# A change to a kernel

A Trainium2 kernel in raw Bass. Each change is traced through the code before it is run; then its result is given, and at the end why.

## The inputs

From the reference program:

~~~python
kernel_name = 'mk_vit_tower_d2_tok_img768_r4_1c9512'
~~~

The reference program's inputs, by name, type and shape:

~~~text
x: float32 [16, 3, 96, 96]
L0_tok_W_proj: float32 [192, 768]
L0_tok_b_proj: float32 [192]
L0_attn_gamma: float32 [192]
L0_attn_beta: float32 [192]
L0_attn_w_qkv: float32 [192, 2304]
L0_attn_w_out: float32 [768, 192]
L0_attn_b_out: float32 [192]
L0_ffn_w_in: float32 [1024, 192]
L0_ffn_g_in: float32 [192]
L0_ffn_w_out: float32 [192, 512]
L0_ffn_g_out: float32 [512]
L1_attn_qkv_weight: float32 [576, 192]
L1_attn_q_bias: float32 [192]
L1_attn_v_bias: float32 [192]
L1_attn_proj_weight: float32 [192, 192]
L1_attn_proj_bias: float32 [192]
L1_attn_ttt_lr_weight: float32 [12, 1, 192]
L1_attn_ttt_lr_bias: float32 [12, 1]
L1_attn_ttt_norm_weight: float32 [12, 16]
L1_attn_ttt_norm_bias: float32 [12, 16]
L1_attn_W1: float32 [12, 16, 16]
L1_attn_b1: float32 [12, 1, 16]
L1_ffn_gate_w: float32 [8, 192]
L1_ffn_w13: float32 [8, 1024, 192]
L1_ffn_w2: float32 [8, 192, 512]
L1_ffn_norm_w: float32 [8, 192]
~~~

## The kernel

This version passes the check below. Parts that the changes do not touch are left out, as marked.

~~~python
import math
from contextlib import ExitStack
import numpy as np
import concourse.bass as bass
from concourse import mybir
F32, BF16, F16, U32 = mybir.dt.float32, mybir.dt.bfloat16, mybir.dt.float16, mybir.dt.uint32
ALU, ACT, AX = mybir.AluOpType, mybir.ActivationFunctionType, mybir.AxisListType
B, NP, D = 16, 36, 192
T = B * NP
CPP = 768
KC = CPP // 128
NT = -(-T // 128)
HF = D // 2
AH, AD = 12, 64
HP = AH // 2
PAIRS = B // 2
FH = 512
TH, TD = 12, 16
G3 = 3
TT = -(-B // G3)
TR = G3 * NP
E, CAP = 8, int(math.ceil(1.25 * 2 * T / 8))
SH = CAP // 2
PARTS = ((0, 0), (0, 1), (1, 0))
MAGIC = 12582912.0
ROWS = {}
# ... lines 27 to 31 left out
NROW = _at
def rows_of(i):
    return min(128, T - 128 * i)
def tower(nc, d, out):
    ctx = ExitStack()
    with ctx:
        def sb(name, shape, dt=F32):
            return ctx.enter_context(nc.sbuf_tensor(name, shape, dt))
        def sem(name):
            return ctx.enter_context(nc.semaphore(name))
        bank = [ctx.enter_context(nc.psum_tensor(f"bank{i}", [128, 512], F32)) for i in range(8)]
        v_scr = nc.dram_tensor("v_scratch", (T, AH * 2 * AD), F16).ap()
        V_W, K_W, WQKV_W = B * HP * 128, HP * B * 72, 2 * 3 * AH * AD
# ... lines 45 to 54 left out
        w13p, w2p = [], []
# ... lines 56 to 84 left out
        P = carve(at, 3, 432)
        P16 = carve(at, 2, 2, 432, dt=F16)
        PT = carve(at, 2, 2, 768, rows=72, dt=F16)
# ... lines 88 to 96 left out
        CZ = carve(at, TT, 2 * D + TH, rows=TR)
        XH = carve(at, TT, D, rows=TR)
        GG = carve(at, TT, D, rows=TR)
        o_sq = at[0]
        SQ = carve(at, TT, D, rows=TR)
# ... lines 102 to 105 left out
        KM_N, PAD = 2 * G3 * 2 * (HF + 1), 32
        KM_W = (KM_N + PAD) // 2
# ... lines 108 to 114 left out
        W_N = 2 * 2 * G3 * HF
# ... lines 116 to 119 left out
        def weight_parts(n, rows=HF):
            nonlocal o_w7
            v = arenaK[0:rows, o_w7:o_w7 + 2 * n].bitcast(F16).rearrange("p (x j n) -> p x j n", x=2, j=2)
            o_w7 += 2 * n
            return v
# ... lines 125 to 153 left out
        def row(name, r=128):
            o, n = ROWS[name]
            return rows[0:r, o:o + n]
# ... lines 157 to 167 left out
        stage_a, stage2 = sb("stage_a", [128, 4 * FH]), sb("stage2", [128, 4, D])
        stage13 = stage_a[0:HF, :].rearrange("p (j n) -> p j n", j=2)
# ... lines 170 to 194 left out
        kw = sb("kw", [128, NT])
        free = [sem(f"bank{i}_evacuated") for i in range(8)]
        full = [sem(f"bank{i}_filled") for i in range(8)]
        dve_s, act_s, pool_s = sem("dve_step"), sem("act_step"), sem("pool_step")
        ln_arg, ln_pow, ln_x = sem("ln_arg"), sem("ln_pow"), sem("ln_x")
        ld = {}
        def loaded(name):
            if name not in ld:
                ld[name] = sem(f"loaded_{name}")
            return ld[name]
        zeroed, idb_made = sem("zeroed"), sem("identity_bf16")
        v_stored, vbd_loaded = sem("v_stored"), [sem(f"v_of_pair{p}_loaded") for p in range(PAIRS)]
        exped, rinved, normed, hbias = sem("exped"), sem("rinved"), sem("normed"), sem("hbias")
        x_round, q_ready, yg_done, sq_done, arg2, pow2, y_round, yi_done = (sem(n) for n in (
            "xi_rounded", "xi_quantised", "y_times_g", "ysq_done", "y_arg", "y_pow", "y_rounded", "yi_quantised"))
        wq_part, wq_sum, wq_done = sem("weight_sums"), sem("weights_rounded"), sem("weights_quantised")
        bdw1_done = sem("bdw1_done")
        split_hi, split_lo = sem("expert_hi"), sem("expert_lo")
        x_hi, x_lo, wv_hi, wv_lo, wqk_hi, wqk_lo, wo_hi, wo_lo = (sem(n) for n in (
            "patch_hi", "patch_lo", "wv_hi", "wv_lo", "wqk_hi", "wqk_lo", "wo_hi", "wo_lo"))
        xn_hi, xn_lo, q_hi, k_hi, v_hi, p_hi, p_lo, ao_hi = (sem(n) for n in (
            "xn_hi", "xn_lo", "q_hi", "k_hi", "v_hi", "p_hi", "p_lo", "ao_hi"))
        tt_sq, tt_var, tt_sqrt, tt_sig, tt_g, tt_ghi, tt_glo = (sem(n) for n in (
            "ttt_square", "ttt_var", "ttt_sqrt", "ttt_sigmoid", "ttt_grad", "ttt_grad_hi", "ttt_grad_lo"))
        tw_hi, tw_lo, x1_hi, k1_hi, km_hi, km_lo, q1_hi = (sem(n) for n in (
            "ttt_weight_hi", "ttt_weight_lo", "ttt_x_hi", "ttt_k_hi", "ttt_k_masked_hi", "ttt_k_masked_lo", "ttt_q_hi"))
        w_hi, w_lo, z_copied, sq_lo, e_done, o_done, o_hi, o_lo = (sem(n) for n in (
            "ttt_w_hi", "ttt_w_lo", "ttt_z_copied", "ttt_zsq_lo", "ttt_rstd_spread",
            "ttt_out", "ttt_out_hi", "ttt_out_lo"))
        mk_done, pos_done, lam, ex1, cw_done, xs_f, xs_hi, xs_done = (sem(n) for n in (
            "mask_done", "pos_done", "logit_gap", "gap_exp", "cw_done", "xs_scaled", "xs_hi", "xs_lo"))
        oh_done, oht_done, z_done, acth, act_done, yp_done, moe_combined = (sem(n) for n in (
            "onehot", "onehotT", "z_split", "act_hi", "act_lo", "y_split", "moe_combined"))
        fin, stored = sem("output_ready"), sem("output_stored")
        use, count = {}, [0] * 8
        ring = [0, list(range(8))]
        def plan(*key, at=None):
            if at is None:
                at = ring[1][ring[0] % len(ring[1])]
                ring[0] += 1
            use[key] = (at, count[at])
            count[at] += 1
# ... lines 237 to 243 left out
        for hp in range(HP):
# ... lines 245 to 248 left out
            for n in range(2):
                plan("q", hp, n)
        for s in range(PAIRS + 3):
            if s < PAIRS:
                plan("S", s)
# ... lines 254 to 262 left out
        FFN_ORDER = [("xiT", 0), ("xiT", 1), ("xiT", 2), ("gate", 0), ("gate", 1), ("xiT", 3), ("xiT", 4)] + [
# ... lines 264 to 311 left out
        def at_bank(*key):
            return bank[use[key][0]]
        def claim(eng, *key):
            b, n = use[key]
            if n:
                eng.wait_ge(free[b], n)
            return bank[b]
        def wait_full(eng, *key):
            b, n = use[key]
            eng.wait_ge(full[b], n + 1)
            return bank[b]
        def wait_evac(eng, *key):
            b, n = use[key]
            eng.wait_ge(free[b], n + 1)
        def fills(ins, *key):
            ins.then_inc(full[use[key][0]], 1)
        def frees(ins, *key):
            ins.then_inc(free[use[key][0]], 1)
        class Steps:
            def __init__(self, eng, s):
                self.eng, self.s, self.n = eng, s, 0
            def do(self, ins):
                ins.then_inc(self.s, 1)
                self.n += 1
            def settle(self):
                if self.n:
                    self.eng.wait_ge(self.s, self.n)
            def then(self, ins):
                self.do(ins)
                self.settle()
        def split_high(act, e):
            if e == 0:
                wait_full(act, "PV", PAIRS - 1)
            act.wait_ge(loaded("e13"), 16 * (e + 1))
            act.wait_ge(loaded("e2"), 16 * (e + 1))
            nc.scalar.activation(w13p[e][:, 0], stage13, ACT.Copy).then_inc(split_hi, 1)
            nc.scalar.activation(w2p[e][:, 0], stage2[:], ACT.Copy).then_inc(split_hi, 1)
        def split_low(pool, e):
            pool.wait_ge(split_hi, 2 * e + 2)
            nc.gpsimd.tensor_tensor(w13p[e][:, 1], stage13, w13p[e][:, 0], ALU.subtract).then_inc(split_lo, 1)
            nc.gpsimd.tensor_tensor(w2p[e][:, 1], stage2[:], w2p[e][:, 0], ALU.subtract).then_inc(split_lo, 1)
        block = ctx.enter_context(nc.Block())
        @block.sync
        def _(sp):
            def load(dst, name, src=None):
                sp.dma_start(dst, d[name] if src is None else src).then_inc(loaded(name), 16)
            for k in range(KC):
                sp.dma_start(xraw[:, k, :], d["xT"][:, k, :]).then_inc(loaded(f"x{k}"), 16)
                sp.dma_start(wpraw[:, k, :], d["wpT"][:, k, :]).then_inc(loaded(f"x{k}"), 16)
            load(rows[:], "rows", d["rows"].partition_broadcast(128))
            load(idf[:], "idf")
            load(cols[:], "cols")
            load(idh[:], "idh")
            for name, o in (("wv", 2 * AH * AD), ("wk", AH * AD), ("wq", 0)):
                load(wqkvraw[:, :, o:o + AH * AD], name, d["wqkv"][:, :, o:o + AH * AD])
            load(stage13, "w_in")
            load(stage2[:], "w_out2")
            for name, t in [("tri", tri), ("iota", iota), ("iota8", iota8), ("slot", slot),
                            ("bmask", bmask), ("hsel", hsel), ("bd", bd), ("nw", nw), ("wvT", wb[:, :, D:2 * D]),
                            ("wkn", wkn), ("w1s", w1s), ("wpj", wpj), ("gateT", gateT)]:
                load(t if name == "wvT" else t[:], name)
            load(wa[:], "wa")
            load(wb[:, :, 2 * D:], "lrT")
            for i in range(NT):
                r = rows_of(i)
                wait_evac(sp, "v", i, 0)
                wait_evac(sp, "v", i, 1)
                sp.dma_start(v_scr[128 * i:128 * i + r, :], v_sb[0:r, i].rearrange("p h c x -> p (h c x)")).then_inc(v_stored, 16)
            sp.wait_ge(v_stored, 16 * NT)
            sp.wait_ge(zeroed, 2)
            src = v_scr.rearrange("(b k) (h y n) -> y k b h n", k=NP, h=HP, y=2)
            for b in range(B):
                for y_ in range(2):
                    sp.dma_start(Vbd[NP * y_:NP * y_ + NP, b, :, y_].rearrange("p h c x -> p h (c x)"),
                                 src[y_, :, b]).then_inc(vbd_loaded[b // 2], 16)
            sp.wait_ge(wq_done, 2)
            load(woraw, "woT")
            for e in range(E):
                if e == 0:
                    sp.wait_ge(wo_lo, 1)
                if e:
                    sp.wait_ge(split_lo, 2 * e)
                    sp.wait_ge(split_hi, 2 * e)
                sp.dma_start(stage13, d["w13"][:, e]).then_inc(loaded("e13"), 16)
                sp.dma_start(stage2[:], d["w2"][:, e]).then_inc(loaded("e2"), 16)
            for i in range(NT):
                r = rows_of(i)
                sp.wait_ge(fin, i + 1)
                sp.dma_start(out[128 * i:128 * i + r, :], h[0:r, i, :]).then_inc(stored, 16)
            sp.wait_ge(stored, 16 * NT)
        @block.tensor
        def _(pe):
            mm, tr = nc.tensor.matmul, nc.tensor.transpose
            for i in range(NT):
# ... lines 406 to 416 left out
            def x_transposed(key, ln, tiles=range(NT)):
                pe.wait_ge(loaded("idf"), 16)
                for i in tiles:
                    r = rows_of(i)
                    bk = claim(pe, key, i)
                    pe.wait_ge(ln_x, NT * ln + i + 1)
                    for j in range(2):
                        ins = tr(bk[0:HF, 128 * j:128 * j + r], xc[0:r, i, HF * j:HF * j + HF], idf[0:r, 0:r])
                    fills(ins, key, i)
# ... lines 426 to 458 left out
            def output_projection(i):
                pe.wait_ge(wo_lo, 1)
                r = rows_of(i)
                wait_evac(pe, "PV", min(PAIRS - 1, (128 * (i + 1) - 1) // 72))
                bk = claim(pe, "wo", i)
                for hp in range(HP):
                    for n, (a_, w_) in enumerate(PARTS):
                        ins = mm(bk[0:r, 0:D], aoT[:, a_, hp, 128 * i:128 * i + r], woT[:, w_, hp, :],
                                 start=hp + n == 0, stop=hp == HP - 1 and n == 2)
                fills(ins, "wo", i)
# ... lines 469 to 503 left out
            def xi_transposed(i):
                r = rows_of(i)
                bk = claim(pe, "xiT", i)
                pe.wait_ge(q_ready, i + 1)
                bv = bk[0:HF, :].bitcast(BF16)
                for j in range(2):
                    ins = tr(bv[:, 128 * j:128 * j + r], xi[0:r, i, HF * j:HF * j + HF], idb[0:r, 0:r])
                fills(ins, "xiT", i)
            def gate_up(i):
                r = rows_of(i)
                pe.wait_ge(wq_done, 2)
                wait_evac(pe, "xiT", i)
                for key, o in (("gate", FH), ("up", 0)):
                    bk = claim(pe, key, i)
                    for j in range(2):
                        ins = mm(bk[0:r, :], xiT[:, j, 128 * i:128 * i + r], wiq[:, j, o:o + FH], start=j == 0, stop=j == 1)
                    fills(ins, key, i)
# ... lines 521 to 629 left out
            def logits(i):
                r = rows_of(i)
                wait_evac(pe, "x2T", i)
                bk = at_bank("logits")
                for j in range(2):
                    ins = mm(bk[0:r, E * i:E * i + E], xnT[:, j, 128 * i:128 * i + r], gateT[:, j, :], start=j == 0, stop=j == 1)
                if i == NT - 1:
                    fills(ins, "logits")
# ... lines 638 to 676 left out
                                     oh[0:r, e % 2, i, :], start=i == 0 and x == 0, stop=i == NT - 1 and x == 1)
                for s in range(2):
                    for i in range(NT):
                        r = rows_of(i)
                        ins = mm(bk[0:SH, 2 * CAP + 2 * s:2 * CAP + 2 * s + 2], oh[0:r, e % 2, i, SH * s:SH * s + SH],
                                 cwp[0:r, i, e, :], start=i == 0, stop=i == NT - 1)
                fills(ins, "z", e)
            def up_gate(e):
                pe.wait_ge(z_done, e + 1)
                pe.wait_ge(split_hi, 2 * e + 2)
                pe.wait_ge(split_lo, 2 * e + 2)
                for rnd in range(2):
                    for key, o in (("g", 0), ("u", FH)):
                        bk = claim(pe, key, e, rnd)
                        for m in range(2):
                            f = o + 128 * (2 * rnd + m)
                            n = 0
                            for wx, zx in ((0, 0), (0, 1), (1, 0)):
                                for j in range(2):
                                    ins = mm(bk[:, CAP * m:CAP * m + CAP], w13p[e][:, wx, j, f:f + 128], zp[:, zx, j, :],
                                             start=n == 0, stop=n == 5)
                                    n += 1
                        fills(ins, key, e, rnd)
            def down(e):
                pe.wait_ge(act_done, e + 1)
                bk = claim(pe, "y", e)
                for s in range(2):
                    n = 0
                    for m in range(4):
                        for wx, ax in ((0, 0), (0, 1), (1, 0)):
                            ins = mm(bk[0:SH, D * s:D * s + D], actp[:, ax, m, SH * s:SH * s + SH], w2p[e][:, wx, m, :],
                                     start=n == 0, stop=n == 11)
                            n += 1
                fills(ins, "y", e)
# ... lines 711 to 734 left out
        def _(dve):
            st_ = Steps(dve, dve_s)
            v = nc.vector
            def stats(i, A, c, second=None):
                r = rows_of(i)
                st_.then(v.bn_stats(st[0:r, i, :], h[0:r, i, :]))
                st_.then(v.bn_aggr(mv[0:r, i, :], st[0:r, i, :]))
                if second:
                    st_.do(v.tensor_scalar(arg[0:r, NT + i:NT + i + 1], mv[0:r, i, 1:2], *second, ALU.mult, ALU.add))
                v.tensor_scalar(arg[0:r, i:i + 1], mv[0:r, i, 1:2], A, c, ALU.mult, ALU.add).then_inc(ln_arg, 1)
            def normalise(n, i, last=True):
                r = rows_of(i)
                dve.wait_ge(ln_pow, n)
                ins = v.tensor_scalar(xc[0:r, i, :], h[0:r, i, :], mv[0:r, i, 0:1], rs[0:r, i:i + 1], ALU.subtract, ALU.mult)
                if last:
                    ins.then_inc(ln_x, 1)
                return ins
# ... lines 752 to 773 left out
            dve.wait_ge(loaded("w_out2"), 16)
            v.tensor_reduce(wsum[0:HF, 0:1], stage13[:, :, :], AX.XY, ALU.add, apply_absolute_value=True).then_inc(wq_part, 1)
            v.tensor_reduce(wsum[:, 1:2], stage2[:, :, :], AX.XY, ALU.add, apply_absolute_value=True).then_inc(wq_part, 1)
            for i in range(NT):
                r = rows_of(i)
# ... lines 779 to 792 left out
            for hp in range(HP):
                if hp == 2:
                    st_.then(v.tensor_scalar(stage2[:], stage2[:], sw[:, 1:2], 1.0, ALU.mult, ALU.min))
                    v.tensor_scalar(stage2[:], stage2[:], -1.0, MAGIC, ALU.max, ALU.add).then_inc(wq_sum, 1)
                if hp == 3:
                    st_.then(v.tensor_scalar(stage13[:], stage13[:], sw[0:HF, 0:1], 1.0, ALU.mult, ALU.min))
                if hp == 4:
                    v.tensor_scalar(stage13[:], stage13[:], -1.0, MAGIC, ALU.max, ALU.add).then_inc(wq_sum, 1)
                for n in range(2):
                    bk = wait_full(dve, "k", hp, n)
# ... lines 803 to 845 left out
            def residual(i):
                r = rows_of(i)
                bk = wait_full(dve, "wo", i)
                frees(v.tensor_tensor(h[0:r, i, :], bk[0:r, 0:D], h[0:r, i, :], ALU.add), "wo", i)
                wait_evac(dve, "wo", i)
                stats(i, 1.0 + 1e-6, 1e-11)
            dve.wait_ge(hbias, 1)
            for s in range(PAIRS + 3):
# ... lines 854 to 875 left out
                if 0 <= p < PAIRS:
                    bk = wait_full(dve, "PT", p, 1)
                    if p >= 2:
                        wait_full(dve, "PV", p - 2)
                    frees(v.tensor_copy(PT[:, p % 2, 1, :], bk[0:72, :].bitcast(F16)[:, 0:768]), "PT", p, 1)
                p = s - 3
                if 0 <= p < PAIRS:
                    bk = wait_full(dve, "PV", p)
                    dve.wait_ge(ao_hi, p + 1)
                    o = slice(72 * p, 72 * p + 72)
# ... lines 886 to 966 left out
            def heads(ap, n):
                return ap[:, n * NH3:(n + 1) * NH3]
            def flat(x, n):
                return x[:, 3 * n:3 * n + 3, :].rearrange("p t (h c) -> p (t h) c", c=TD)
            def bc(ap):
                return ap.unsqueeze(2).broadcast_to([TR, NH3, TD])
# ... lines 973 to 989 left out
            def linear(n):
                for t in range(3 * n, 3 * n + 3):
                    bk = wait_full(dve, "B", t)
                    frees(v.tensor_tensor(CZ[:, t, :], bk[0:TR, 0:2 * D + TH], rowb[:, :], ALU.add), "B", t)
                for t in range(3 * n, 3 * n + 3):
                    bk = wait_full(dve, "A", t)
                    dve.wait_ge(k1_hi, t + 1)
                    if t >= 3:
                        dve.wait_ge(km_lo, t - 2)
                    frees(v.tensor_tensor(K16[:, t % 3, 1, :], bk[0:TR, 0:D], K16[:, t % 3, 0, :], ALU.subtract), "A", t)
            def w_step(t):
                for j in range(2):
                    bk = wait_full(dve, "gW", t, j)
                    if t >= 2 and j == 0:
                        dve.wait_ge(w_lo, t - 1)
                    frees(v.tensor_tensor(Wt[:, t % 2, j, :].rearrange("p (g n) -> p g n", g=G3),
                                          bk[0:HF + 1, 0:G3 * HF].rearrange("p (g n) -> p g n", g=G3),
                                          bd[:, :].unsqueeze(1).broadcast_to([HF + 1, G3, HF]), ALU.mult), "gW", t, j)
            def q_low():
                for jo in range(2):
                    for m in range(2):
                        bk = wait_full(dve, "Q", jo, m)
                        dve.wait_ge(q1_hi, 2 * jo + m + 1)
                        o = slice(288 * m, 288 * m + 288)
                        frees(v.scalar_tensor_tensor(out=q16[0:HF, 1, jo, o], in0=bk[0:HF, 0:288], scalar=cols[:, 8 + jo:9 + jo],
                                                     in1=q16[0:HF, 0, jo, o], op0=ALU.add, op1=ALU.subtract), "Q", jo, m)
            def rstd_spread(n):
                wait_evac(dve, "var", 3 * n + 2)
                r_ = rstd(n, 2 + n + 1)
                e_ = E16[:, 3 * n:3 * n + 3]
                rb = r_.rearrange("p (t h) -> p t h", h=TH).unsqueeze(3).broadcast_to([TR, 3, TH, TD])
                st_.then(v.tensor_copy(e_[:, :, 0, :].rearrange("p t (h c) -> p t h c", c=TD), rb))
                v.tensor_tensor(e_[:, :, 1, :].rearrange("p t (h c) -> p t h c", c=TD), rb,
                                e_[:, :, 0, :].rearrange("p t (h c) -> p t h c", c=TD), ALU.subtract).then_inc(e_done, 1)
# ... lines 1024 to 1097 left out
            for i in range(NT):
                r = rows_of(i)
                bk = wait_full(dve, "proj", i)
                frees(v.tensor_tensor(h[0:r, i, :], bk[0:r, 0:D], h[0:r, i, :], ALU.add), "proj", i)
                wait_evac(dve, "proj", i)
                stats(i, 1.0, 1e-5, (1.0 + 0.25e-6, 0.25e-11))
                if i >= 1:
# ... lines 1105 to 1163 left out
            def onehots(e):
                if e >= 2:
                    wait_full(dve, "z", e - 2)
                for i in range(NT):
                    r = rows_of(i)
                    ins = v.tensor_scalar(oh[0:r, e % 2, i, :], iota[0:r, :], posf[0:r, i, e:e + 1], None, ALU.is_equal)
                    if i < NT - 1:
                        st_.do(ins)
                ins.then_inc(oh_done, 1)
            def onehots_t(e):
                wait_evac(dve, "posb", e, 0)
                wait_evac(dve, "posb", e, 1)
                if e >= 2:
                    dve.wait_ge(moe_combined, e - 1)
                st_.do(v.tensor_scalar(ohT[:, e % 2, 0, :], posb[:, :], slot[:, 0:1], None, ALU.is_equal))
                v.tensor_scalar(ohT[:, e % 2, 1, :], posb[:, :], slot[:, 1:2], None, ALU.is_equal).then_inc(oht_done, 1)
            def z_split(e):
                wait_evac(dve, "z", e)
                if e >= 1:
                    wait_full(dve, "u", e - 1, 1)
                st_.then(v.tensor_copy(zp[:, 0], zf[:, :, :]))
                v.tensor_tensor(zp[:, 1], zf[:, :, :], zp[:, 0], ALU.subtract).then_inc(z_done, 1)
                st_.then(v.tensor_tensor(cws[:, e % 2, :], cwx[:, e % 2, :, 0], cwx[:, e % 2, :, 1], ALU.add))
# ... lines 1187 to 1229 left out
        def _(act):
            st_ = Steps(act, act_s)
            a = nc.scalar.activation
            def table(function):
                act.wait_ge(pool_s, 1)
                st_.then(a(warm[:, :], half_[:, 0:1], function, scale=-1.0))
# ... lines 1236 to 1262 left out
            for hp in range(HP):
                if hp == 4:
                    act.wait_ge(wq_sum, 1)
                    a(w2q[:], stage2[:], ACT.Identity, bias=nmagic[:, 0:1]).then_inc(wq_done, 1)
                for n in range(2):
                    bk = wait_full(act, "k", hp, n)
# ... lines 1269 to 1273 left out
                for n in range(2):
                    bk = wait_full(act, "q", hp, n)
                    a(qT[:, 0, hp, 288 * n:288 * n + 288], bk[:, 0:288], ACT.Copy, scale=AD ** -0.5).then_inc(q_hi, 1)
            act.wait_ge(wq_sum, 2)
            a(wiq[:], stage13[:], ACT.Identity, bias=nmagic[0:HF, 0:1]).then_inc(wq_done, 1)
            for s in range(PAIRS + 3):
                if s < PAIRS:
                    wait_evac(act, "S", s)
                    a(P[:, s % 3, :], P[:, s % 3, :], ACT.Exp).then_inc(exped, 1)
                p = s - 2
                if 0 <= p < PAIRS:
                    if p >= 2:
                        wait_full(act, "PV", p - 2)
                    bk = wait_full(act, "PT", p, 0)
                    frees(a(PT[:, p % 2, 0, :], bk[0:72, :].bitcast(F16)[:, 0:768], ACT.Copy), "PT", p, 0)
                p = s - 1
                if 0 <= p < PAIRS:
                    act.wait_ge(normed, p + 1)
                    if p >= 2:
                        wait_full(act, "PT", p - 2, 0)
                    a(P16[:, p % 2, 0, :], P[:, p % 3, :], ACT.Copy).then_inc(p_hi, 1)
                p = s - 3
                if 0 <= p < PAIRS:
                    bk = wait_full(act, "PV", p)
                    a(aoT[:, 0, :, 72 * p:72 * p + 72], bk[:, 0:432].rearrange("p (h q) -> p h q", h=HP),
                      ACT.Copy).then_inc(ao_hi, 1)
                if s == 4:
                    act.wait_ge(loaded("woT"), 16)
                    a(woT[:, 0], woraw, ACT.Copy).then_inc(wo_hi, 1)
            split_high(act, 0)
            table(ACT.Silu)
            for name in ("wa", "wpj"):
                act.wait_ge(loaded(name), 16)
            a(wa16[:, 0], wa[:, :, :], ACT.Copy).then_inc(tw_hi, 1)
            a(wpj16[:, 0], wpj[:, :, :], ACT.Copy).then_inc(tw_hi, 1)
            def xi_quantised(tiles):
                for i in tiles:
                    r = rows_of(i)
                    act.wait_ge(x_round, i + 1)
                    a(xi[0:r, i, :], xc[0:r, i, :], ACT.Identity, bias=nmagic[0:r, 0:1]).then_inc(q_ready, 1)
                for i in tiles:
                    r = rows_of(i)
                    bk = wait_full(act, "xiT", i)
                    frees(a(xiT[:, :, 128 * i:128 * i + r],
                            bk[0:HF, :].bitcast(BF16)[:, 0:256].rearrange("p (j n) -> p j n", j=2)[:, :, 0:r], ACT.Copy), "xiT", i)
            xi_quantised(range(3))
            for s in range(NT + 3):
                if s < NT:
                    i, r = s, rows_of(s)
                    bk = wait_full(act, "gate", i)
                    frees(a(sg[0:r, i % 4, :], bk[0:r, :], ACT.Silu, scale=c1[0:r, i:i + 1]), "gate", i)
                if s == 0:
                    xi_quantised(range(3, NT))
# ... lines 1327 to 1357 left out
            def k_high(t):
                bk = wait_full(act, "A", t)
                if t >= 3:
                    act.wait_ge(km_hi, t - 2)
                a(K16[:, t % 3, 0, :], bk[0:TR, 0:D], ACT.Copy).then_inc(k1_hi, 1)
            def z_square(n):
                wait_evac(act, "B", 3 * n + 2)
                a(SQ[:, 3 * n:3 * n + 3, :], CZ[:, 3 * n:3 * n + 3, D:2 * D], ACT.Square).then_inc(tt_sq, 1)
            def rates(n):
                a(sig[:, 3 * n:3 * n + 3, :], CZ[:, 3 * n:3 * n + 3, 2 * D:], ACT.Sigmoid).then_inc(tt_sig, 1)
            def roots(k):
                n = k % 2
                if k < 2:
                    act.wait_ge(tt_var, k + 1)
                else:
                    for t in range(3 * n, 3 * n + 3):
                        wait_evac(act, "var", t)
                a(hv[1][:, n * 36:n * 36 + 36], hv[0][:, n * 36:n * 36 + 36], ACT.Sqrt).then_inc(tt_sqrt, 1)
            def gradient_high(n):
                act.wait_ge(tt_g, n + 1)
                a(G16[:, 3 * n:3 * n + 3, 0, :], GG[:, 3 * n:3 * n + 3, :], ACT.Copy).then_inc(tt_ghi, 1)
            table(ACT.Sqrt)
            z_square(0)
            for t in range(3):
                k_high(t)
            roots(0)
            rates(0)
            table(ACT.Sqrt)
            split_high(act, 1)
            for t in range(3, 6):
                k_high(t)
            gradient_high(0)
            z_square(1)
            act.wait_ge(zeroed, 5)
            for j in range(2):
                for n in range(2):
                    bk = wait_full(act, "Q", j, n)
                    a(q16[0:HF, 0, j, 288 * n:288 * n + 288], bk[0:HF, 0:288], ACT.Identity, bias=cols[:, 8 + j:9 + j])
# ... lines 1396 to 1400 left out
            def w_high(t):
                wait_evac(act, "gW", t, 0)
                wait_evac(act, "gW", t, 1)
                if t >= 2:
                    wait_full(act, "Z", t - 2)
                a(W16[t % 2][:, 0], Wt[:, t % 2], ACT.Copy).then_inc(w_hi, 1)
            def z_high(u):
                bk = wait_full(act, "Z", u)
                z = bk[0:HF, 0:2 * TR]
                a(zT[:, u], z.rearrange("p (j n) -> p j n", j=2), ACT.Copy).then_inc(z_copied, 1)
                if u >= 2:
                    wait_full(act, "var", u - 2)
                frees(a(sq16[:, u % 2, 0, :], z, ACT.Square), "Z", u)
            w_high(0)
            w_high(1)
            split_high(act, 2)
            gradient_high(1)
            for t in range(2, TT + 2):
                if t < TT:
                    w_high(t)
                z_high(t - 2)
                if t == 6:
                    roots(2)
            roots(3)
            table(ACT.Exp)
            split_high(act, 3)
            for n in range(2):
                act.wait_ge(o_done, n + 1)
                for j in range(2):
                    c = slice(3 * TR * n, 3 * TR * (n + 1))
                    ins = a(xnp[:, 0, j, c].rearrange("p (t n) -> p t n", t=3), zT[:, 3 * n:3 * n + 3, j, :], ACT.Copy)
                    if j == 0:
                        st_.do(ins)
                ins.then_inc(o_hi, 1)
            for i in range(NT):
                r = rows_of(i)
                bk = wait_full(act, "x2T", i)
                if i == 0:
                    wait_full(act, "proj", NT - 1)
                frees(a(xnT[:, :, 128 * i:128 * i + r], bk[0:HF, 0:256].rearrange("p (j n) -> p j n", j=2)[:, :, 0:r],
                        ACT.Copy), "x2T", i)
            for i in range(NT):
                r = rows_of(i)
                act.wait_ge(xs_f, i + 1)
                a(xsp[0:r, 0, i, :], xs[0:r, i, :], ACT.Copy).then_inc(xs_hi, 1)
            act.wait_ge(lam, 1)
            a(wts[:, :, 1], wts[:, :, 0], ACT.Exp).then_inc(ex1, 1)
            table(ACT.Silu)
            split_high(act, 4)
            for s in range(E):
                if s >= 1:
                    act.wait_ge(oht_done, s)
                for c in range(2):
                    bk = wait_full(act, "posb", s, c)
                    n = (384, T - 384)[c]
                    frees(a(posb[:, 384 * c:384 * c + n], bk[0:SH, 0:n], ACT.Copy), "posb", s, c)
                bk = wait_full(act, "z", s)
                if s >= 1:
                    act.wait_ge(z_done, s)
                if s >= 2:
                    act.wait_ge(yp_done, s - 1)
                for j in range(2):
                    st_.do(a(zf[:, j, :], bk[0:HF, CAP * j:CAP * j + CAP], ACT.Copy, scale=nw[:, j, s:s + 1]))
                frees(a(cwx[:, s % 2], bk[0:SH, 2 * CAP:2 * CAP + 4].rearrange("p (s x) -> p s x", s=2), ACT.Copy), "z", s)
                if s in (1, 3, 5):
                    split_high(act, 5 + s // 2)
                for rnd in range(2):
                    bk = wait_full(act, "g", s, rnd)
                    if s >= 1:
                        wait_evac(act, "u", s - 1, rnd)
                    frees(a(sgm[:, rnd, :], bk[:, 0:2 * CAP], ACT.Silu), "g", s, rnd)
                wait_evac(act, "u", s, 0)
                wait_evac(act, "u", s, 1)
                if s >= 1:
                    wait_full(act, "y", s - 1)
                a(actp[:, 0], actf[:, :, :], ACT.Copy).then_inc(acth, 1)
        @block.gpsimd
        def _(pool):
            st_ = Steps(pool, pool_s)
            g = nc.gpsimd
            g.memset(half_[:], -0.5).then_inc(pool_s, 1)
            st_.n += 1
# ... lines 1483 to 1489 left out
            def power(sem_in, n, i, o, sem_out):
                r = rows_of(i)
                pool.wait_ge(sem_in, n)
                g.tensor_tensor(rs[0:r, o + i:o + i + 1], arg[0:r, o + i:o + i + 1], half_[0:r, 0:1], ALU.pow).then_inc(sem_out, 1)
            def weight_low(n, w, w16):
                pool.wait_ge(tw_hi, n + 1)
                g.tensor_tensor(w16[:, 1], w[:, :, :], w16[:, 0], ALU.subtract).then_inc(tw_lo, 1)
            for i in range(NT):
                power(ln_arg, i + 1, i, 0, ln_pow)
            for n in range(2):
                pool.wait_ge(wqk_hi, n + 1)
                o = slice(768 - 768 * n, 1536 - 768 * n)
                g.tensor_tensor(wqkv[:, 1, :, o], wqkvraw[:, :, o], wqkv[:, 0, :, o], ALU.subtract).then_inc(wqk_lo, 1)
            pool.wait_ge(wqk_lo, 2)
            pool.wait_ge(wv_lo, 1)
            wait_full(pool, "embed", NT - 1)
            g.memset(arenaV[0:72, :], 0.0).then_inc(zeroed, 1)
            pool.wait_ge(ln_x, NT)
            pool.wait_ge(loaded("rows"), 16)
            for i in range(NT):
                r = rows_of(i)
                ins = g.tensor_tensor(h[0:r, i, :], h[0:r, i, :], row("b_out", r), ALU.add)
                if i < NT - 1:
                    st_.do(ins)
            ins.then_inc(hbias, 1)
            for p in range(PAIRS):
                pool.wait_ge(rinved, p + 1)
                pv = P[:, p % 3, :].rearrange("p (h k) -> p h k", k=NP)
                g.tensor_tensor(pv, pv, ri[:, p % 2, :].unsqueeze(2).broadcast_to([128, AH, NP]), ALU.mult).then_inc(normed, 1)
                if p == 4:
                    pool.wait_ge(wo_hi, 1)
                    g.tensor_tensor(woT[:, 1], woraw, woT[:, 0], ALU.subtract).then_inc(wo_lo, 1)
            for i in range(NT):
                power(ln_arg, NT + i + 1, i, 0, ln_pow)
            split_low(pool, 0)
            weight_low(0, wa, wa16)
            weight_low(1, wpj, wpj16)
            for s in range(NT + 1):
                if s < NT:
                    i, r = s, rows_of(s)
                    wait_evac(pool, "up", i)
                    g.tensor_tensor(sg[0:r, i % 4, :], y[0:r, i % 3, :], row("g_out", r), ALU.mult).then_inc(yg_done, 1)
                if s >= 1:
                    power(arg2, s, s - 1, NT, pow2)
            weight_low(2, bdw1, base16)
            for i in range(NT):
                power(ln_arg, 2 * NT + i + 1, i, 0, ln_pow)
            g.memset(xnp[:, :, :, T:], 0.0).then_inc(zeroed, 1)
            wait_full(pool, "down", NT - 1)
            st_.do(g.memset(W16f[:, :, W_N:], 0.0))
            st_.do(g.memset(base16f[:, 4 * HF:], 0.0))
            st_.settle()
            for t in range(TT):
                st_.do(g.memset(Kmf[t][:, KM_N:], 0.0))
# ... lines 1544 to 1548 left out
            for t in range(TT):
                wait_evac(pool, "A", t)
                for x, done in enumerate((km_hi, km_lo)):
                    g.tensor_tensor(Km[t][:, x, :, :, 0:HF],
                                    K16[:, t % 3, x, :].rearrange("p (j n) -> p j n", j=2).unsqueeze(1).broadcast_to([TR, G3, 2, HF]),
                                    bmask[:, :].unsqueeze(2).unsqueeze(3).broadcast_to([TR, G3, 2, HF]), ALU.mult).then_inc(done, 1)
                if t == 0:
                    st_.do(g.memset(qtb[:, :, T:], 0.0))
                    st_.do(g.memset(q16[:, 1, :, :], 0.0))
                    st_.then(g.memset(q16[0:HF, 0, :, T:], 0.0))
                    g.memset(q16[HF:HF + 1, 0, :, :], 1.0).then_inc(zeroed, 1)
                    pool.wait_ge(zeroed, 5)
                if t == 2:
                    split_low(pool, 1)
            for t in range(TT):
                if t == 2:
                    split_low(pool, 2)
                pool.wait_ge(w_hi, t + 1)
                g.tensor_tensor(W16[t % 2][:, 1], Wt[:, t % 2], W16[t % 2][:, 0], ALU.subtract).then_inc(w_lo, 1)
            pool.wait_ge(ln_x, 2 * NT)
            for i in range(NT):
                r = rows_of(i)
                ins = g.tensor_tensor(h[0:r, i, :], h[0:r, i, :], row("pb", r), ALU.add)
                if i < NT - 1:
                    st_.do(ins)
            ins.then_inc(hbias, 1)
            split_low(pool, 3)
            for i in range(NT):
                r = rows_of(i)
                pool.wait_ge(ln_arg, 3 * NT + i + 1)
                both = [x[0:r, :].rearrange("p (x n) -> p x n", x=2)[:, :, i] for x in (rs, arg, half_)]
                g.tensor_tensor(both[0], both[1], both[2], ALU.pow).then_inc(ln_pow, 1)
                if i == 1:
                    wait_full(pool, "proj", NT - 1)
                    st_.then(g.memset(lg[:], 0.0))
                    g.memset(posf[:], 0.0).then_inc(zeroed, 1)
            split_low(pool, 4)
            split_low(pool, 5)
            split_low(pool, 6)
            split_low(pool, 7)
def laid_out(x):
    c = np.ascontiguousarray
    def tiles(a, p):
        return c(a.reshape(a.shape[0] // p, p, *a.shape[1:]).swapaxes(0, 1))
    patches = x["x"].reshape(B, 3, 6, 16, 6, 16).transpose(1, 3, 5, 0, 2, 4).reshape(CPP, T)
    rows = [x["L1_attn_v_bias"], x["L0_tok_b_proj"], x["L1_attn_ttt_lr_bias"].reshape(-1), x["L0_attn_b_out"], x["L0_ffn_g_in"],
            x["L0_ffn_g_out"], x["L1_attn_proj_bias"], x["L1_attn_ttt_norm_weight"].reshape(-1),
            x["L1_attn_ttt_norm_bias"].reshape(-1), x["L1_attn_b1"].reshape(-1)]
    qkv = x["L1_attn_qkv_weight"]
    img = np.arange(TR) // NP
    head = np.arange(HF) // TD
    return {
        "xT": tiles(patches, 128),
        "wpT": tiles(x["L0_tok_W_proj"].T, 128),
        "rows": np.concatenate(rows),
        "cols": c(np.concatenate([x[n].reshape(2, HF) for n in (
            "L0_attn_gamma", "L0_attn_beta", "L1_attn_ttt_norm_weight", "L1_attn_ttt_norm_bias", "L1_attn_q_bias")]).T),
        "wqkv": tiles(x["L0_attn_w_qkv"], HF),
        "woT": tiles(x["L0_attn_w_out"], 128),
        "w_in": tiles(x["L0_ffn_w_in"].T, HF),
        "w_out2": tiles(x["L0_ffn_w_out"].T, 128),
        "wa": tiles(qkv[0:2 * D].T, HF),
        "wvT": tiles(qkv[2 * D:].T, HF),
        "wkn": tiles(qkv[D:2 * D], HF),
        "lrT": tiles(x["L1_attn_ttt_lr_weight"].reshape(TH, D).T, HF),
        "w1s": tiles(x["L1_attn_W1"].reshape(D, TD), HF),
        "wpj": tiles(x["L1_attn_proj_weight"].T, HF),
        "gateT": tiles(x["L1_ffn_gate_w"].T, HF),
        "nw": tiles(x["L1_ffn_norm_w"].T, HF),
        "w13": c(x["L1_ffn_w13"].transpose(2, 0, 1).reshape(2, HF, E, 2 * FH).transpose(1, 2, 0, 3)),
        "w2": c(x["L1_ffn_w2"].transpose(2, 0, 1).reshape(4, 128, E, D).transpose(1, 2, 0, 3)),
        "idf": np.eye(128, dtype=np.float32),
        "idh": np.eye(128, dtype=np.float16),
        "tri": np.triu(np.ones((128, 128)), 1).astype(np.float16),
        "iota": c(np.broadcast_to(np.arange(CAP), (128, CAP)).astype(np.float16)),
        "iota8": c(np.broadcast_to(np.arange(E), (128, E)).astype(np.float32)),
        "slot": np.arange(CAP).reshape(2, SH).T.astype(np.float32).copy(),
        "bmask": (img[:, None] == np.arange(G3)).astype(np.float32),
        "hsel": c((np.arange(D)[:, None] // TD == np.arange(TH)).astype(np.float16).reshape(2, HF, TH).swapaxes(0, 1)),
        "bd": np.concatenate([head[:, None] == head[None, :], np.ones((1, HF), bool)]).astype(np.float32),
    }
def kernel(**inputs):
    import concourse.bacc as _bacc
    from concourse.bass_utils import run_bass_kernel_spmd as _run
    nc = _bacc.Bacc("TRN2", target_bir_lowering=False, num_devices=1)
    arrays = laid_out({k: np.asarray(v) for k, v in inputs.items()})
    d = {}
    for name, a in arrays.items():
        d[name] = nc.dram_tensor(f"in_{name}", a.shape, mybir.dt.from_np(a.dtype), kind="ExternalInput").ap()
    out = nc.dram_tensor("out_0", (T, D), F32, kind="ExternalOutput").ap()
    tower(nc, d, out)
    r = _run(nc, [{f"in_{k}": a for k, a in arrays.items()}], core_ids=[0])
    return r.results[0]["out_0"].reshape(B, NP, D)
~~~

## The check

Each version is built for the chip and then run in the instruction-level simulator with its race detector on. The run must end, and the outputs must be finite and agree with the reference within bounds. A version can fail by a data race, a semaphore race, a deadlock, NaN or inf, wrong values, a read of memory that it has not written, or a refusal by the build. The simulator fills memory that was never written with NaN and refuses most reads of bytes that still belong to an earlier tile. The race detector takes semaphore waits and drains, with what follows from them, as order. Queue order serves between TensorE's matmuls and transposes, except in the row-tile case below; on another engine it does not order a compute instruction's write after an earlier compute instruction's read, whatever the distance. It also counts as data races, when nothing orders them, two engines on one PSUM bank and 32-partition quadrant, reads included; two matmuls from different row tiles of one tiling mode into one bank and quadrant; and two Pool instructions in which different Q7 cores both read or both write the same 16 partitions, the cores being counted from each operand's start partition. A wait on an engine's compute instruction covers its earlier compute instructions. Most reads of SBUF or PSUM bytes last written under another tensor's name are refused, padding included.

## Change 1, to the kernel above

~~~diff
--- before.py
+++ after.py
@@ -209,7 +209,9 @@
             "xi_rounded", "xi_quantised", "y_times_g", "ysq_done", "y_arg", "y_pow", "y_rounded", "yi_quantised"))
         wq_part, wq_sum, wq_done = sem("weight_sums"), sem("weights_rounded"), sem("weights_quantised")
         bdw1_done = sem("bdw1_done")
-        split_hi, split_lo = sem("expert_hi"), sem("expert_lo")
+        ehi_loaded = [sem(f"expert{e}_hi_loaded") for e in range(E)]
+        elo_loaded = [sem(f"expert{e}_lo_loaded") for e in range(E)]
+        negated = sem("expert_hi_negated")
         x_hi, x_lo, wv_hi, wv_lo, wqk_hi, wqk_lo, wo_hi, wo_lo = (sem(n) for n in (
             "patch_hi", "patch_lo", "wv_hi", "wv_lo", "wqk_hi", "wqk_lo", "wo_hi", "wo_lo"))
         xn_hi, xn_lo, q_hi, k_hi, v_hi, p_hi, p_lo, ao_hi = (sem(n) for n in (
@@ -339,17 +341,21 @@
             def then(self, ins):
                 self.do(ins)
                 self.settle()
-        def split_high(act, e):
+        def expert_high(pool, e):
             if e == 0:
-                wait_full(act, "PV", PAIRS - 1)
-            act.wait_ge(loaded("e13"), 16 * (e + 1))
-            act.wait_ge(loaded("e2"), 16 * (e + 1))
-            nc.scalar.activation(w13p[e][:, 0], stage13, ACT.Copy).then_inc(split_hi, 1)
-            nc.scalar.activation(w2p[e][:, 0], stage2[:], ACT.Copy).then_inc(split_hi, 1)
-        def split_low(pool, e):
-            pool.wait_ge(split_hi, 2 * e + 2)
-            nc.gpsimd.tensor_tensor(w13p[e][:, 1], stage13, w13p[e][:, 0], ALU.subtract).then_inc(split_lo, 1)
-            nc.gpsimd.tensor_tensor(w2p[e][:, 1], stage2[:], w2p[e][:, 0], ALU.subtract).then_inc(split_lo, 1)
+                wait_full(pool, "PV", PAIRS - 1)
+            if e == E - 1:
+                wait_full(pool, "proj", NT - 1)
+            nc.gpsimd.dma_start(w13p[e][:, 0], d["w13"][:, e]).then_inc(ehi_loaded[e], 16)
+            nc.gpsimd.dma_start(w2p[e][:, 0], d["w2"][:, e]).then_inc(ehi_loaded[e], 16)
+        def negate_high(act, e):
+            act.wait_ge(ehi_loaded[e], 32)
+            nc.scalar.activation(w13p[e][:, 1], w13p[e][:, 0], ACT.Copy, scale=-1.0).then_inc(negated, 1)
+            nc.scalar.activation(w2p[e][:, 1], w2p[e][:, 0], ACT.Copy, scale=-1.0).then_inc(negated, 1)
+        def expert_low(pool, e):
+            pool.wait_ge(negated, 2 * e + 2)
+            nc.gpsimd.dma_start(w13p[e][:, 1], d["w13"][:, e], accum_op=ALU.add).then_inc(elo_loaded[e], 16)
+            nc.gpsimd.dma_start(w2p[e][:, 1], d["w2"][:, e], accum_op=ALU.add).then_inc(elo_loaded[e], 16)
         block = ctx.enter_context(nc.Block())
         @block.sync
         def _(sp):
@@ -386,14 +392,6 @@
                                  src[y_, :, b]).then_inc(vbd_loaded[b // 2], 16)
             sp.wait_ge(wq_done, 2)
             load(woraw, "woT")
-            for e in range(E):
-                if e == 0:
-                    sp.wait_ge(wo_lo, 1)
-                if e:
-                    sp.wait_ge(split_lo, 2 * e)
-                    sp.wait_ge(split_hi, 2 * e)
-                sp.dma_start(stage13, d["w13"][:, e]).then_inc(loaded("e13"), 16)
-                sp.dma_start(stage2[:], d["w2"][:, e]).then_inc(loaded("e2"), 16)
             for i in range(NT):
                 r = rows_of(i)
                 sp.wait_ge(fin, i + 1)
@@ -683,8 +681,8 @@
                 fills(ins, "z", e)
             def up_gate(e):
                 pe.wait_ge(z_done, e + 1)
-                pe.wait_ge(split_hi, 2 * e + 2)
-                pe.wait_ge(split_lo, 2 * e + 2)
+                pe.wait_ge(ehi_loaded[e], 32)
+                pe.wait_ge(elo_loaded[e], 32)
                 for rnd in range(2):
                     for key, o in (("g", 0), ("u", FH)):
                         bk = claim(pe, key, e, rnd)
@@ -1300,7 +1298,7 @@
                 if s == 4:
                     act.wait_ge(loaded("woT"), 16)
                     a(woT[:, 0], woraw, ACT.Copy).then_inc(wo_hi, 1)
-            split_high(act, 0)
+            negate_high(act, 0)
             table(ACT.Silu)
             for name in ("wa", "wpj"):
                 act.wait_ge(loaded(name), 16)
@@ -1383,7 +1381,7 @@
             roots(0)
             rates(0)
             table(ACT.Sqrt)
-            split_high(act, 1)
+            negate_high(act, 1)
             for t in range(3, 6):
                 k_high(t)
             gradient_high(0)
@@ -1413,7 +1411,7 @@
                 frees(a(sq16[:, u % 2, 0, :], z, ACT.Square), "Z", u)
             w_high(0)
             w_high(1)
-            split_high(act, 2)
+            negate_high(act, 2)
             gradient_high(1)
             for t in range(2, TT + 2):
                 if t < TT:
@@ -1423,7 +1421,7 @@
                     roots(2)
             roots(3)
             table(ACT.Exp)
-            split_high(act, 3)
+            negate_high(act, 3)
             for n in range(2):
                 act.wait_ge(o_done, n + 1)
                 for j in range(2):
@@ -1446,7 +1444,7 @@
             act.wait_ge(lam, 1)
             a(wts[:, :, 1], wts[:, :, 0], ACT.Exp).then_inc(ex1, 1)
             table(ACT.Silu)
-            split_high(act, 4)
+            negate_high(act, 4)
             for s in range(E):
                 if s >= 1:
                     act.wait_ge(oht_done, s)
@@ -1463,7 +1461,7 @@
                     st_.do(a(zf[:, j, :], bk[0:HF, CAP * j:CAP * j + CAP], ACT.Copy, scale=nw[:, j, s:s + 1]))
                 frees(a(cwx[:, s % 2], bk[0:SH, 2 * CAP:2 * CAP + 4].rearrange("p (s x) -> p s x", s=2), ACT.Copy), "z", s)
                 if s in (1, 3, 5):
-                    split_high(act, 5 + s // 2)
+                    negate_high(act, 5 + s // 2)
                 for rnd in range(2):
                     bk = wait_full(act, "g", s, rnd)
                     if s >= 1:
@@ -1521,9 +1519,10 @@
                     g.tensor_tensor(woT[:, 1], woraw, woT[:, 0], ALU.subtract).then_inc(wo_lo, 1)
             for i in range(NT):
                 power(ln_arg, NT + i + 1, i, 0, ln_pow)
-            split_low(pool, 0)
             weight_low(0, wa, wa16)
             weight_low(1, wpj, wpj16)
+            for e in range(E - 1):
+                expert_high(pool, e)
             for s in range(NT + 1):
                 if s < NT:
                     i, r = s, rows_of(s)
@@ -1531,6 +1530,7 @@
                     g.tensor_tensor(sg[0:r, i % 4, :], y[0:r, i % 3, :], row("g_out", r), ALU.mult).then_inc(yg_done, 1)
                 if s >= 1:
                     power(arg2, s, s - 1, NT, pow2)
+            expert_low(pool, 0)
             weight_low(2, bdw1, base16)
             for i in range(NT):
                 power(ln_arg, 2 * NT + i + 1, i, 0, ln_pow)
@@ -1559,10 +1559,10 @@
                     g.memset(q16[HF:HF + 1, 0, :, :], 1.0).then_inc(zeroed, 1)
                     pool.wait_ge(zeroed, 5)
                 if t == 2:
-                    split_low(pool, 1)
+                    expert_low(pool, 1)
             for t in range(TT):
                 if t == 2:
-                    split_low(pool, 2)
+                    expert_low(pool, 2)
                 pool.wait_ge(w_hi, t + 1)
                 g.tensor_tensor(W16[t % 2][:, 1], Wt[:, t % 2], W16[t % 2][:, 0], ALU.subtract).then_inc(w_lo, 1)
             pool.wait_ge(ln_x, 2 * NT)
@@ -1572,7 +1572,7 @@
                 if i < NT - 1:
                     st_.do(ins)
             ins.then_inc(hbias, 1)
-            split_low(pool, 3)
+            expert_low(pool, 3)
             for i in range(NT):
                 r = rows_of(i)
                 pool.wait_ge(ln_arg, 3 * NT + i + 1)
@@ -1582,10 +1582,11 @@
                     wait_full(pool, "proj", NT - 1)
                     st_.then(g.memset(lg[:], 0.0))
                     g.memset(posf[:], 0.0).then_inc(zeroed, 1)
-            split_low(pool, 4)
-            split_low(pool, 5)
-            split_low(pool, 6)
-            split_low(pool, 7)
+            expert_high(pool, E - 1)
+            expert_low(pool, 4)
+            expert_low(pool, 5)
+            expert_low(pool, 6)
+            expert_low(pool, 7)
 def laid_out(x):
     c = np.ascontiguousarray
     def tiles(a, p):
~~~

### Trace

1. The diff, hunk by hunk.
 - Semaphores: `split_hi` and `split_lo` go. `ehi_loaded[e]`, `elo_loaded[e]` (8 each) and `negated` arrive.
 - Helpers: `split_high`/`split_low` become `expert_high` (Pool DMA into `[:, 0]`), `negate_high` (ACT, minus high into `[:, 1]`) and `expert_low` (Pool accumulating DMA into `[:, 1]`).
 - SP: the eight staged loads into `stage13` and `stage2` go, with their waits on `wo_lo`, `split_lo` and `split_hi`.
 - PE `up_gate`: waits on `ehi_loaded[e]` and `elo_loaded[e]` at 32.
 - ACT: six call sites are renamed in place, the first still ahead of `table(ACT.Silu)`.
 - Pool: `split_low(pool, 0)` leaves its place; seven `expert_high` calls come after `weight_low(1, wpj, wpj16)`; `expert_low(0)` follows the FFN loop; experts 1 to 6 keep their places as `expert_low`; `expert_high(E - 1)` and `expert_low(7)` are at the end.

2. Semaphore values. Each `ehi_loaded[e]` receives two DMAs of 16, and every wait on it is 32, so both must have landed in full. The same holds for `elo_loaded[e]`. `negated` rises by 2 per expert on ACT alone, in the order 0 to 7 (`5 + s // 2` gives 5, 6, 7 at s = 1, 3, 5). `expert_low(e)` waits for 2e + 2. No wait can be met by a different mix of increments.

3. Shapes and legality. `d["w13"]` is laid out as (96, 8, 2, 1024), so `[:, e]` is [96, 2, 1024], matching `w13p[e][:, 0]`. `d["w2"]` is (128, 8, 4, 192), so its slice is [128, 4, 192]. The source is fp32 and the destination is read as fp16 parts. The Trainium skill's DMA page ties casting and accumulating DMAs to GpSimd, and these are issued from `nc.gpsimd`. Whether a cast and an accumulate may go together in one DMA, and in which precision the sum is taken, the Trainium skill does not say; no verdict rests on that.

4. Ordering around the low part. Is the accumulate's read-modify-write ordered after ACT's write of minus high? `pool.wait_ge(negated, 2 * e + 2)` precedes both DMAs, so yes. ACT's own read of the high part follows `act.wait_ge(ehi_loaded[e], 32)`. PE reads after both 32 waits. Each of these edges holds once the instructions can be reached.

5. Can they be reached? First trip, ACT's stream after attention:
 - `negate_high(act, 0)`, whose first line is `act.wait_ge(ehi_loaded[e], 32)` with e = 0;
 - `table(ACT.Silu)`;
 - waits for `wa` and `wpj`;
 - `a(wa16[:, 0], wa[:, :, :], ACT.Copy).then_inc(tw_hi, 1)`;
 - `a(wpj16[:, 0], wpj[:, :, :], ACT.Copy).then_inc(tw_hi, 1)`.
 Both printed increments of `tw_hi` therefore come after the wait for expert 0's high part.

6. The Pool stream at the same stage, after the `power(ln_arg, NT + i + 1, i, 0, ln_pow)` loop:
 - `weight_low(0, wa, wa16)`, beginning `pool.wait_ge(tw_hi, n + 1)`, that is `tw_hi >= 1`;
 - `weight_low(1, wpj, wpj16)`, that is `tw_hi >= 2`;
 - only then `for e in range(E - 1): expert_high(pool, e)`.
 The only increments of `ehi_loaded[0]` are the two DMAs inside `expert_high(pool, 0)`.

7. Can either wait be met another way? `ehi_loaded[0]` starts at 0, and no other line of the new code raises it, so ACT needs Pool to pass `weight_low(1)`. Pool needs `tw_hi` at 2. The third use, `weight_low(2, bdw1, base16)`, waits for 3, so at least one more increment of `tw_hi` exists in left-out lines. Even if that one came early and let `weight_low(0)` through, it alone would make only 1, and `weight_low(1)` still needs 2. For the increments to be spent correctly, the two printed ACT copies must supply the two that `weight_low(0)` and `weight_low(1)` wait for, and both are behind `negate_high(act, 0)`. The cycle closes: ACT waits for Pool's DMA, and Pool waits for ACT's copies.

8. How did the kernel before the change avoid this? There `split_high(act, 0)` waited for loads issued on SP, which depended on `wo_lo`. Pool raises `wo_lo` at p = 4 of the attention loop, well ahead. Pool's `split_low(0)` then waited only on ACT work in front of the `tw_hi` copies. Moving the load to Pool, behind `weight_low(1)`, is what turns the chain into a loop.

9. Does the machine surely arrive at both waits? Attention itself uses none of the new semaphores. `woraw` is still loaded by SP after `wq_done`, ACT copies it at s == 4, and Pool raises `wo_lo`. PE's output projection and DVE's `residual` follow and raise `ln_arg` without needing ACT's later work, so Pool gets through the power loop and halts at a `tw_hi` wait. ACT ends its attention loop and halts at `ehi_loaded[0]`. Engine queues are strictly in order for ACT and GpSimd, by the Trainium skill's PSUM page, so neither passes its wait.

10. Remaining places, briefly. Where `w13p[e]` and `w2p[e]` lie is set in left-out lines, so whether loading experts 1 to 6 this early meets FFN buffers cannot be judged from the print. `expert_high(7)` waits for `proj`'s last fill, after which the DMA is issued. Counting the printed semaphores gives roughly 150, under the 256 on the core, of which some are reserved. Neither the early loads nor `expert_high(7)` is reached before the stop in steps 5 to 7.

11. Weighing. The loop between ACT's `ehi_loaded[0] >= 32` and Pool's `tw_hi >= 2` is certain on every schedule, and it comes before any expert DMA is issued. The possible arena race and the precision of the accumulate lie behind it. The forecast is a deadlock.

Verdict before the run: it deadlocks (chance of passing: 2 in 100).

### Result

The version deadlocked.

~~~text
DeadlockException: Deadlock detected!
simulate(): machine quiescent with 15 timeline(s) still parked — deadlock:
  Core 0: ACT waits for PL, PL waits for ACT.
  Core 0: ACT is stuck at I-4838 (Activation, kernel.py:353): expert0_hi_loaded (Sem149) is 0 and must be >= 32. PL I-5320 (DMACopy, kernel.py:349) would add 16, but comes 2 instructions after I-5316, where PL is stuck; 1 more instruction would add to it.
  Core 0: PL is stuck at I-5316 (TensorTensor, kernel.py:1494): ttt_weight_hi (Sem189) is 0 and must be >= 1. ACT I
~~~

## Trying a fix

Steps 5 to 7 found this. ACT I-4838 needs `expert0_hi_loaded` at 32 while it is 0; PL I-5316 needs `ttt_weight_hi` at 1 while it is 0. The message is cut after "ACT I". Putting `negate_high(act, 0)` behind both `tw_hi` copies leaves Pool's order intact.

~~~diff
--- before.py
+++ after.py
@@ -1299,5 +1299,4 @@
                     act.wait_ge(loaded("woT"), 16)
                     a(woT[:, 0], woraw, ACT.Copy).then_inc(wo_hi, 1)
-            negate_high(act, 0)
             table(ACT.Silu)
             for name in ("wa", "wpj"):
@@ -1305,4 +1304,5 @@
             a(wa16[:, 0], wa[:, :, :], ACT.Copy).then_inc(tw_hi, 1)
             a(wpj16[:, 0], wpj[:, :, :], ACT.Copy).then_inc(tw_hi, 1)
+            negate_high(act, 0)
             def xi_quantised(tiles):
                 for i in tiles:
~~~

The two copies need only loads from SP, so `tw_hi` reaches 2, Pool issues `expert_high(0)`, and ACT then gets its 32. Later negations find their high loads issued by Pool before it waits on `negated`. Two hidden risks remain: the early loads of experts 1 to 6 may meet buffers placed in left-out lines, and the accumulating cast may lose the low part. They keep the chance moderate. Chance of passing: 66 in 100.

The patched version passed the check.

The run confirms that moving ACT's call cures the cycle and ends with values in bounds; the patched version was not run on a chip. It gives up only the negation's place ahead of the two copies. Moving Pool's load loop ahead of the two `weight_low` calls would also break the cycle. The forecast's "issued by Pool before it waits on `negated`" is false for expert 7: `expert_low(pool, 3)` waits for 8 before `expert_high(pool, E - 1)`. Its own negation still follows safely.

## Why change 1 failed

The deciding rule is in the code, with in-order queues from the Trainium skill's PSUM page: a wait cannot be met by an instruction queued behind a wait that depends on it. Before the change SP issued expert 0's loads, which needed nothing from Pool later than `wo_lo`, raised ahead of both `weight_low` calls. A chip would hang too, since ScalarE and GpSimd queues are strict FIFO (not run on a chip).

The trace in hindsight. The forecast was right. Steps 5 to 7 decided it, and they hold.

Step 10's semaphore count holds too: the printed ones come to 152.

Step 7 leaned on an unseen third `tw_hi` increment but allowed for it either way. Step 10 left open the early loads against left-out buffers, and step 3 the cast with accumulate. The patched version keeps both the early loads and the accumulate and passes the check. For the simulator this shows that the early loads race with nothing and that the cast with accumulate is accepted with outputs in bounds; it does not show in which precision the sum is taken, and it settles nothing for a chip.

To carry over. When a load moves from one engine's queue to another's, list the waits ahead of it on the new queue and check that none needs, directly or through another engine, an instruction that the load's consumer issues only after waiting for that load.
